# A change to a kernel

A Trainium2 kernel in raw Bass. Each change is traced through the code before it is run; then its result is given, and at the end why.

## The inputs

The reference program's inputs, by name, type and shape:

~~~text
x: float32 [16, 100, 256]
ctx_1024: float32 [16, 361, 256]
mask_Bx1x1xS2_ik0: int32 [16, 1, 1, 361]
mask_BxSxS2_bf0: bool [16, 100, 361]
g_xattn: float32 [2]
g_ffn: float32 [2]
L0_xattn_wq: float32 [256, 256]
L0_xattn_bq: float32 [256]
L0_xattn_wk: float32 [256, 256]
L0_xattn_bk: float32 [256]
L0_xattn_wv: float32 [256, 256]
L0_xattn_bv: float32 [256]
L0_xattn_wo: float32 [256, 256]
L0_xattn_bo: float32 [256]
L0_ffn_w_g: float32 [256, 8]
L0_ffn_c_fc: float32 [8, 256, 1024]
L0_ffn_c_proj: float32 [8, 1024, 256]
L1_xattn_w_qs: float32 [16, 256, 64]
L1_xattn_w_ks: float32 [16, 256, 64]
L1_xattn_w_vs: float32 [16, 256, 64]
L1_xattn_W_o: float32 [256, 1024]
L1_xattn_b_o: float32 [256]
L1_xattn_gamma: float32 [256]
L1_xattn_beta: float32 [256]
L1_ffn_router_w: float32 [256, 8]
L1_ffn_router_b: float32 [8]
L1_ffn_routing_weights: float32 [256, 8]
L1_ffn_W1: float32 [8, 256, 512]
L1_ffn_b1: float32 [8, 512]
L1_ffn_W2: float32 [8, 512, 256]
L1_ffn_b2: float32 [8, 256]
~~~

## The kernel

This version passes the check below. Parts that the changes do not touch are left out, as marked.

~~~python
from contextlib import ExitStack
import concourse.bass as bass
from concourse import mybir
F32 = mybir.dt.float32
F32R = mybir.dt.float32r
I32 = mybir.dt.int32
U32 = mybir.dt.uint32
U8 = mybir.dt.uint8
ALU = mybir.AluOpType
ACT = mybir.ActivationFunctionType
AX = mybir.AxisListType
P = 128
B, S, L, D = 16, 100, 361, 256
H = 16
E = 8
DK = D // P
PAIRS = B // 2
KTS = [(k, min(P, L - k)) for k in range(0, L, P)]
KT_N = len(KTS)
# ... lines 20 to 28 left out
class Counted:
    def __init__(self, nc, name, per, pre=0):
        self.sem, self.per, self.pre = nc.alloc_semaphore(name), per, pre
    def credit(self, eng):
        eng.sem_inc(self.sem, self.per)
    def before(self, k):
        return self.per + k
    def at(self, i, k):
        return self.per + self.pre + i * self.per + k
def wait(eng, counted, i, k):
    value = counted.at(i, k)
# ... lines 40 to 43 left out
        self.sem, self.n = nc.alloc_semaphore(name), 0
# ... lines 45 to 50 left out
class LoopChain:
    def __init__(self, nc, name, per):
        self.sem, self.per, self.n = nc.alloc_semaphore(name), per, 0
# ... lines 54 to 70 left out
class Layer:
    def __init__(self, n, dh, score_scale):
        self.n, self.scale = n, score_scale
        self.width = H * dh
HEADS = 2 * H
PASSES = ((0, 0), (1, 0), (0, 1))
BANKS = 3
LN2 = L + 1
class Units:
    def __init__(self, layer, units, at=None):
        self.units, self.owner, self.split = units, [], []
        self.count, self.splits = {"A": 0, "D": 0}, 0
        for kind, b, t, p in units:
            eng = "A" if kind == "V" and layer.n and (t + p) % 2 else "D"
            self.count[eng] += 1
            self.splits += kind in ("Q", "K")
            self.owner.append((eng, self.count[eng]))
            self.split.append(self.splits)
        self.slots, index = [], 0
        for slot in at or []:
            self.slots.append([(index + m, u) for m, u in enumerate(slot)])
# ... lines 92 to 122 stand in the diff
    ctx = ExitStack()
    def sb(name, shape, dt=F32):
        return ctx.enter_context(nc.sbuf_tensor(nm + name, shape, dt))
    def ps(name):
        return ctx.enter_context(nc.psum_tensor(nm + name, [P, 512], F32))
    W = layer.width
# ... lines 129 to 131 left out
    k_hi, k_lo = (sb(f"keys_{k}", [P, H // 2, LN2], F32R) for k in ("hi", "lo"))
    q_hi, q_lo = (sb(f"queries_{k}", [P, H // 2, 2 * S], F32R) for k in ("hi", "lo"))
    vt = [sb(f"values{s}", [P, KT_N, W]) for s in range(2)]
    raw = [sb(f"mask_raw{s}", [P, L], U8) for s in range(2)]
    bias = [sb(f"mask_bias{s}", [P, L]) for s in range(2)]
    prob = sb("prob", [P, PAIR_PB, KT_N * P])
# ... lines 138 to 161 stand in the diff
    cx_hi = nc.alloc_semaphore(nm + "context_hi")
    cx_ready = [nc.alloc_semaphore(f"{nm}context_ready{s}") for s in range(2)]
    w_in = [nc.alloc_semaphore(f"{nm}w{w}_in") for w in "kv"]
# ... lines 165 to 171 left out
    def lagging(p, by, i):
        k = p - by
        if k >= STEPS or (k < 0 and isinstance(i, int) and i == 0):
            return None
        return (i - 1, k + STEPS) if k < 0 else (i, k)
# ... lines 177 to 181 left out
    def no_outputs(i, part):
        return part == -1 and isinstance(i, int) and i == 0
    def bank_of(u, before):
        return ps_p[(u - n_pre if before else u) % BANKS]
    def units_of(sched, p):
        return sched.slots[p]
    with nc.Block() as block:
        @block.sync
        def _(sp):
# ... lines 191 to 206 left out
        def _(pool):
# ... lines 208 to 243 left out
        def _(pe):
            def project(u, unit, sched, i):
                kind, s, t, p = unit
                before = sched is pre
                bank = bank_of(u, before)
# ... lines 249 to 262 left out
                if kind in ("K", "V"):
                    if before:
                        pe.wait_ge(w_ready, DK if kind == "K" else 2 * DK)
# ... lines 266 to 276 left out
                elif kind == "V":
                    k0 = KTS[t][0]
                    kn = min(P, LN2 - k0)
                    for m, (k, (a, b)) in enumerate((k, ab) for k in range(DK) for ab in PASSES):
                        ins = nc.tensor.matmul(bank[0:kn, :], cx_parts[s][b][:, k, k0:k0 + kn],
                                               w_parts["v"][a][:, k, p * 512:(p + 1) * 512],
                                               start=m == 0, stop=m == DK * len(PASSES) - 1)
                elif kind == "none" or no_outputs(i, p):
                    pe.wait_ge(unit_done.sem, unit_done.at(i, u))
# ... lines 286 to 317 stand in the diff
                    ins = nc.tensor.transpose(ps_t[:, c * S:(c + 1) * S], prob[0:S, k % PAIR_PB, c * P:(c + 1) * P],
# ... lines 319 to 362 stand in the diff
            pe.wait_ge(zeroed, 7)
            for u, unit in enumerate(pre.units):
                project(u, unit, pre, 0)
            for k in taken.values():
                pe.wait_ge(k.sem, k.before(k.pre))
            iterations(pe, steps)
        def take_values(eng, copy, me, u, unit, sched, i):
            kind, s, t, p = unit
# ... lines 371 to 377 stand in the diff
        def _(act):
            def upper(u, unit, sched, i):
                kind, s, t, p = unit
# ... lines 381 to 387 stand in the diff
                if unit[0] in ("Q", "K"):
                    upper(u, unit, sched, i)
                elif sched.owner[u][0] == "A":
                    take_values(act, nc.scalar.copy, "A", u, unit, sched, i)
            def exp(i, r):
                k = r % PAIR_PB
# ... lines 394 to 419 stand in the diff
            for s, w in enumerate("kv"):
                act.wait_ge(w_in[s], 16)
                for k in range(DK):
                    nc.scalar.copy(w_parts[w][0][:, k, :], vt[s][:, k, :]).then_inc(w_hi, 1)
# ... lines 424 to 427 left out
        def _(dve):
            def lower(u, unit, sched, i):
# ... lines 430 to 433 left out
                nc.vector.tensor_tensor(lo[:, t, 0:n], bank_of(u, before)[:, 0:n], hi[:, t, 0:n],
                                        ALU.subtract).then_inc(taken["D"].sem, 1)
            def count_taken(sched, u, i):
                k, units = sched.owner[u][1] - 1, taken["D"]
                dve.wait_ge(units.sem, units.before(k) if sched is pre else units.at(i, k))
                dve.sem_inc(units.sem, 1)
            def take_outputs(u, unit, sched, i):
# ... lines 441 to 445 left out
                bank = bank_of(u, False)
# ... lines 447 to 453 left out
                nc.vector.bn_stats(T["stats"][0:S, bass.ds(b * 6, 6)], row).then_inc(taken["D"].sem, 1)
            def take(u, unit, sched, i):
                if unit[0] in ("Q", "K"):
                    lower(u, unit, sched, i)
                elif unit[0] == "W":
                    take_outputs(u, unit, sched, i)
                elif unit[0] == "none":
                    count_taken(sched, u, i)
                elif sched.owner[u][0] == "D":
                    take_values(dve, nc.vector.tensor_copy, "D", u, unit, sched, i)
            def find_max(i, g):
                s = g // H
                if g % H == 0:
                    dve.wait_ge(biased[s], i + 1)
                dve.wait_ge(scored.sem, scored.at(i, g // 2 + 1))
# ... lines 469 to 475 stand in the diff
            def invert(i, g):
                k = g % PAIR_PB
                dve.wait_ge(exped.sem, exped.at(i, g + 1))
                nc.vector.reciprocal(inv[0:S, k:k + 1], total[0:S, k:k + 1]).then_inc(inverted.sem, 1)
            def norm(i, g):
                k = g % PAIR_PB
                dve.wait_ge(inverted.sem, inverted.at(i, g + 1))
# ... lines 483 to 518 stand in the diff
                for k in range(DK):
                    dve.wait_ge(w_hi, m * DK + k + 1)
                    nc.vector.tensor_tensor(w_parts[w][1][:, k, :], vt[m][:, k, :], w_parts[w][0][:, k, :],
# ... lines 522 to 526 left out
QUADS = 8
QUAD_TURN, QUAD_VALUE = 1, 2
QUAD_PB, QUAD_PT = 8, 8
FIRST_BANKS = 2
FIRST = 4
def first_schedule(last):
# ... lines 533 to 551 stand in the diff
def attention_first(nc, T, D_):
    layer = Layer(0, 16, 0.25)
    nm = "a_"
    ctx = ExitStack()
    def sb(name, shape, dt=F32):
        return ctx.enter_context(nc.sbuf_tensor(nm + name, shape, dt))
    def ps(name):
        return ctx.enter_context(nc.psum_tensor(nm + name, [P, 512], F32))
    cx = [sb(f"context{s}", [P, DK, L]) for s in range(2)]
    k_hi, k_lo = (sb(f"keys_{k}", [P, DK, LN2], F32R) for k in ("hi", "lo"))
    q_hi, q_lo = (sb(f"queries_{k}", [P, DK, 2, 2 * S], F32R) for k in ("hi", "lo"))
    vt = [sb(f"values{s}", [P, KT_N, 2 * D]) for s in range(2)]
    whole = {"Q": sb("whole_queries", [P, 2 * S]), "K": sb("whole_keys", [P, L])}
    parts = [sb(f"query_part{k}", [P, 2 * S], F32R) for k in range(2)]
    raw = [sb(f"mask_raw{s}", [P, L], I32) for s in range(2)]
# ... lines 567 to 576 stand in the diff
    ps_s = [ps(f"ps_s{j}") for j in range(FIRST)]
    ps_t, ps_o = ps("ps_t"), ps("ps_o")
    ps_p = [ps(f"ps_p{k}") for k in range(FIRST_BANKS)]
    full, final = first_schedule(False), first_schedule(True)
    half = QUADS // 2
    pre = Units(layer, [("Q", 0, 0, 0), ("K", 0, 0, 0), ("Q", 0, 1, 0), ("K", 0, 1, 0)]
                + [("V", 0, t, 0) for t in range(KT_N)])
    n_units, n_pre = len(full.units), len(pre.units)
# ... lines 585 to 592 stand in the diff
    out_ready = Counted(nc, nm + "out_ready", 2)
    unit_done = Counted(nc, nm + "unit_done", n_units, n_pre)
    taken = Counted(nc, nm + "taken", n_units, n_pre)
    whole_ready = Counted(nc, nm + "whole_ready", full.splits, pre.splits)
# ... lines 597 to 606 left out
    def lagging(p, by, i):
        k = p - by
        if k >= QUADS or (k < 0 and isinstance(i, int) and i == 0):
            return None
        return (i - 1, k + QUADS) if k < 0 else (i, k)
# ... lines 612 to 616 left out
    def no_outputs(i, part):
        return part == -1 and isinstance(i, int) and i == 0
    def bank_of(u, before):
        return ps_p[(u - n_pre if before else u) % FIRST_BANKS]
# ... lines 621 to 631 left out
    with nc.Block() as block:
        @block.sync
        def _(sp):
# ... lines 635 to 649 left out
        def _(pool):
# ... lines 651 to 666 left out
                    nc.gpsimd.tensor_tensor(k_lo[:, t, 0:L], whole["K"][:, :], k_hi[:, t, 0:L],
                                            ALU.subtract).then_inc(lo_ready.sem, 1)
                    pool.sem_inc(half_lower.sem, 1)
                    return
                nc.gpsimd.tensor_tensor(parts[1][:, :], whole["Q"][:, :], parts[0][:, :],
                                        ALU.subtract).then_inc(half_lower.sem, 1)
# ... lines 673 to 702 left out
        def _(pe):
            def project(u, unit, sched, i):
                kind, s, t, p = unit
                before = sched is pre
                bank = bank_of(u, before)
# ... lines 708 to 713 left out
                else:
                    pe.wait_ge(taken.sem, taken.at(i, back + 1))
# ... lines 716 to 727 left out
                elif kind == "V":
                    k0, kn = KTS[t]
                    for k in range(DK):
                        ins = nc.tensor.matmul(bank[0:kn, 0:D], cx[s][:, k, k0:k0 + kn], T["wv0"][:, k, :],
                                               start=k == 0, stop=k == DK - 1)
                elif no_outputs(i, p):
# ... lines 734 to 744 stand in the diff
                        ins = nc.tensor.matmul(bank[0:S, 0:D], ot[s][:, k, :], T["wo0"][:, k, :],
                                               start=k == 0, stop=k == FIRST - 1)
                ins.then_inc(unit_done.sem, 1)
            def score(i, p, sched, first_one):
                b, t, e = p // half, p % half // 2, p % 2
                made_in = sched if b else full
                def in_sbuf(kind):
                    k = made_in.split[made_in.find(kind, b, t)[0]]
                    pe.wait_ge(lo_ready.sem, lo_ready.at(i, k if b else k - lo_ready.per))
# ... lines 754 to 758 left out
                pe.wait_ge(maxed.sem, maxed.at(i, FIRST * p))
                q = slice(b * S, (b + 1) * S)
                for m, (qs, ks) in enumerate(((q_hi, k_hi), (q_hi, k_lo), (q_lo, k_hi))):
                    for j in range(FIRST):
                        r = slice(32 * j, 32 * j + 32)
                        ins = nc.tensor.matmul(ps_s[j][0:S, 0:LN2], qs[r, t, e, q], ks[r, t, :],
                                               start=m == 0, stop=m == 2, tile_position=(32 * j, 0))
# ... lines 766 to 772 stand in the diff
                                              T["ident"][0:S, 0:S])
                ins.then_inc(turned.sem, 1)
            def value(j, v, sched, first_one):
                b, t, e = v // half, v % half // 2, v % 2
                if v % half == 0:
                    made_in = sched if b else full
                    if b or not first_one:
                        k = max(made_in.find("V", b)) + 1
                        pe.wait_ge(taken.sem, taken.at(j, k - (0 if b else taken.per)))
                    pe.wait_ge(out_ready.sem, out_ready.at(j, b))
                pe.wait_ge(pt_ready.sem, pt_ready.at(j, FIRST * v + FIRST))
                col = v % half * S
# ... lines 785 to 791 left out
                ins.then_inc(valued.sem, 1)
            def steps(i, sched):
                first_one = isinstance(i, int) and i == 0
                for p in range(len(sched.slots)):
                    units = sched.slots[p]
                    if p < QUADS:
# ... lines 798 to 810 stand in the diff
            for u, unit in enumerate(pre.units):
                project(u, unit, pre, 0)
            pe.wait_ge(zeroed, 5)
            pe.wait_ge(taken.sem, taken.before(n_pre))
            pe.wait_ge(lo_ready.sem, lo_ready.before(pre.splits))
            iterations(pe, steps)
        @block.scalar
        def _(act):
            def upper(u, unit, sched, i):
# ... lines 820 to 822 left out
                act.wait_ge(whole_ready.sem, whole_ready.before(k) if before else whole_ready.at(i, k))
                if kind == "K":
                    if not before:
                        act.wait_ge(scored.sem, keys_free(i, s, t))
                    nc.scalar.copy(k_hi[:, t, 0:L], whole["K"][:, :]).then_inc(hi_ready.sem, 1)
# ... lines 828 to 831 left out
                nc.scalar.copy(parts[0][:, :], whole["Q"][:, :]).then_inc(hi_ready.sem, 1)
            def take(units, sched, i):
                for u, unit in units:
                    if unit[0] in ("Q", "K"):
                        upper(u, unit, sched, i)
            def exp(i, r):
# ... lines 838 to 844 stand in the diff
                act.wait_ge(valued.sem, valued.at(j, v + 1 - QUAD_PT // FIRST))
                nc.scalar.copy(pt[:, k % QUAD_PT, :], ps_t[:, 0:KT_N * S]).then_inc(pt_ready.sem, 1)
            def steps(i, sched):
# ... lines 848 to 861 stand in the diff
            iterations(act, steps)
        @block.vector
        def _(dve):
            def make_whole(u, unit, sched, i):
                kind, s, t, p = unit
                before = sched is pre
                bank = bank_of(u, before)
# ... lines 869 to 873 left out
                    ins = nc.vector.tensor_scalar(whole["Q"][:, :], bank[:, 0:2 * S], T["bq_col"][:, t:t + 1], None, ALU.add)
                else:
                    dve.wait_ge(kept[s], 1 if before else i + 2 - s)
                    ins = nc.vector.scalar_tensor_tensor(whole["K"][:, :], bank[:, 0:L], T["bk_col"][:, t:t + 1],
                                                         keep[s][:, :], ALU.add, ALU.mult)
                ins.then_inc(whole_ready.sem, 1)
                dve.wait_ge(whole_ready.sem, whole_ready.before(k) if before else whole_ready.at(i, k))
                dve.sem_inc(taken.sem, 1)
# ... lines 882 to 884 left out
            def take_values(u, unit, sched, i):
# ... lines 886 to 891 left out
                kn = KTS[t][1]
                dst = vt[s][0:kn, t, :].rearrange("p (h d) -> p h d", h=H)[:, :, 0:16]
                nc.vector.tensor_tensor(dst, bank_of(u, before)[0:kn, 0:D].rearrange("p (h d) -> p h d", h=H),
                                        T["bv_row"][0:kn, :].rearrange("p (h d) -> p h d", h=H),
                                        ALU.add).then_inc(taken.sem, 1)
            def take_outputs(u, unit, sched, i):
                kind, s, t, p = unit
                if no_outputs(i, p):
                    dve_own.skip(dve, 2)
                    dve.wait_ge(taken.sem, taken.at(i, u))
                    dve.sem_inc(taken.sem, 1)
                    return
                bank = bank_of(u, False)
# ... lines 905 to 909 left out
                nc.vector.bn_stats(T["stats"][0:S, bass.ds(b * 6, 6)], x).then_inc(taken.sem, 1)
            def take(units, sched, i):
                for u, unit in units:
                    if not no_outputs(i, unit[3]):
                        dve.wait_ge(unit_done.sem, unit_done.before(u + 1) if sched is pre else unit_done.at(i, u + 1))
                    if unit[0] in ("Q", "K"):
# ... lines 916 to 923 stand in the diff
                s = g // H
                if g % H == 0:
                    dve.wait_ge(biased[s], i + 1)
                dve.wait_ge(scored.sem, scored.at(i, g // FIRST + 1))
                dve.wait_ge(turned.sem, turned.at(i, g + 1 - QUAD_PB))
                apart(dve)
                k = g % QUAD_PB
                nc.vector.tensor_tensor_reduce(out=prob[0:S, k, 0:L], in0=ps_s[g % FIRST][0:S, 0:L],
# ... lines 932 to 980 stand in the diff
    ctx.close()
class Norm:
    GROUPS, PER = 4, 4
    def __init__(self, nc, T, nm, ctx, banks):
        self.nc, self.T, self.banks = nc, T, banks
# ... lines 986 to 993 left out
        self.normed = nc.alloc_semaphore(nm + "normed")
# ... lines 995 to 997 left out
        nc, T = self.nc, self.T
# ... lines 999 to 1026 left out
    def turn(self, pe, q, nth):
        nc, T = self.nc, self.T
        pe.wait_ge(self.normed, nth)
        for k in range(DK):
            for j in range(self.PER):
                c = (q * self.PER + j) * D + k * P
                ins = nc.tensor.transpose(self.banks[q * DK + k][:, j * S:(j + 1) * S], T["xn"][0:S, c:c + P],
                                          T["ident"][0:S, 0:S])
            ins.then_inc(self.turned, 1)
# ... lines 1036 to 1039 left out
def normalise(nc, T, nm, z_first, from_x, router):
    with ExitStack() as ctx:
        banks = [ctx.enter_context(nc.psum_tensor(f"{nm}bank{k}", [P, 512], F32)) for k in range(8)]
        norm = Norm(nc, T, nm, ctx, banks)
# ... lines 1044 to 1114 left out
def feed_forward(nc, n, T, D_, out):
    nm = f"f{n}_"
    ctx = ExitStack()
    def sb(name, shape, dt=F32):
        return ctx.enter_context(nc.sbuf_tensor(nm + name, shape, dt))
# ... lines 1120 to 1129 left out
    slot, row, valid = sb("slot", [P, 2, B]), sb("row", [P, 2, B]), sb("valid", [P, 2, B])
# ... lines 1131 to 1134 left out
    before = sb("before", [P, TILES, E])
# ... lines 1136 to 1138 left out
    ps = [ctx.enter_context(nc.psum_tensor(f"{nm}ps{k}", [P, 512], F32)) for k in range(8)]
# ... lines 1140 to 1251 left out
    norm = Norm(nc, T, nm, ctx, ps) if n == 0 else None
# ... lines 1253 to 1267 left out
        nc.tensor.matmul(ps[1][0:S, 0:2 * B * E], T["earlier"][0:S, 0:S], one_hots, start=True, stop=True)
# ... lines 1269 to 1355 left out
                def turn(rows, s, taken_before):
                    pe.wait_ge(rows_in[s], 16 * rows)
                    pe.wait_ge(xt_ready.sem, taken_before)
                    for k in range(DK):
                        for j in range(4):
                            ins = nc.tensor.transpose(ps[k][:, j * P:(j + 1) * P], xe[s][:, j, k * P:(k + 1) * P], T["ident"][:, :])
                    ins.then_inc(x_turned.sem, 1)
# ... lines 1363 to 1542 left out
                def turn(i, s):
                    pe.wait_ge(rows_in[s], 16 * (i + 1))
                    wait(pe, xt_ready, i, s - 1)
                    for k in range(DK):
                        ins = nc.tensor.transpose(ps[s][:, k * P:(k + 1) * P], xe[s][:, k * P:(k + 1) * P], T["ident"][:, :])
                    ins.then_inc(x_turned.sem, 1)
# ... lines 1549 to 1560 left out
                        ins = nc.tensor.transpose(ps[4 + s][:, f * P:(f + 1) * P], hg[s][:, f * P:(f + 1) * P], T["ident"][:, :])
# ... lines 1562 to 1661 left out
def gated_two_layers(nc, a, out):
    ctx = ExitStack()
    def sb(name, shape, dt=F32):
        return ctx.enter_context(nc.sbuf_tensor(name, shape, dt))
    T, D_ = {"apart": Apart(nc)}, dict(a)
# ... lines 1667 to 1670 left out
    T["ident"], T["ones"], T["earlier"] = sb("ident", [P, P]), sb("ones", [P, P]), sb("earlier", [P, P])
# ... lines 1672 to 1813 left out
~~~

## The check

Each version is built for the chip and then run in the instruction-level simulator with its race detector on. The run must end, and the outputs must be finite and agree with the reference within bounds. A version can fail by a data race, a semaphore race, a deadlock, NaN or inf, wrong values, a read of memory that it has not written, or a refusal by the build. The simulator fills memory that was never written with NaN and refuses most reads of bytes that still belong to an earlier tile.

## Change 1, to the kernel above

~~~diff
--- before.py
+++ after.py
@@ -92,31 +92,33 @@
             index += len(slot)
     def find(self, kind, b, t=None):
         return [u for u, x in enumerate(self.units) if x[0] == kind and x[1] == b and t in (None, x[2])]
-STEPS = H
+PAIR_STEPS = H
+STEPS = PAIR_STEPS // 2
 LAG_TURN, LAG_VALUE = 1, 2
-PAIR_PB, PAIR_PT = 8, 4
-SETS = 4
+PAIR_PB, PAIR_PT = 8, 8
 def second_schedule(last):
-    at = [[] for _ in range(STEPS + LAG_VALUE + 3)]
+    layer = Layer(1, 64, 1.0 / 16)
+    at = [[] for _ in range(STEPS + LAG_VALUE + 2)]
+    half = STEPS // 2
+    for p in range(half):
+        at[p] += [("K", 1, 2 * p, 0), ("K", 1, 2 * p + 1, 0)]
     parts = [(t, p) for t in range(KT_N) for p in range(2)]
-    half = STEPS // 2
-    for t in range(half):
-        at[t].append(("K", 1, t, 0))
     for m, (t, p) in enumerate(parts):
-        at[LAG_VALUE + m].append(("V", 1, t, p))
-    at[LAG_VALUE + 1].append(("W", 1, 0, -1))
+        at[(1, 1, 3, 3, 4, 4)[m]].append(("V", 1, t, p))
+    at[LAG_VALUE].append(("W", 1, 0, -1))
+    if last:
+        at[half + LAG_VALUE].append(("W", 0, 0, 0))
+        at[STEPS + LAG_VALUE].append(("W", 1, 0, 0))
+        return Units(layer, [u for slot in at for u in slot], at)
+    for p in range(half):
+        at[half + p] += [("K", 0, 2 * p, 0), ("Q", 0, 2 * p, 0), ("K", 0, 2 * p + 1, 0), ("Q", 0, 2 * p + 1, 0)]
+    for m, (t, p) in enumerate(parts):
+        at[half + (1, 1, 2, 3, 3, 3)[m]].append(("V", 0, t, p))
     at[half + LAG_VALUE].append(("W", 0, 0, 0))
-    if last:
-        at[STEPS + LAG_VALUE + 2].append(("W", 1, 0, 0))
-        return Units(Layer(1, 64, 1.0 / 16), [u for slot in at for u in slot], at)
-    for t in range(half):
-        at[half + t] += [("Q", 0, t, 0), ("K", 0, t, 0)]
-    for m, (t, p) in enumerate(parts):
-        at[half + LAG_VALUE + m].append(("V", 0, t, p))
     at = at[:STEPS]
     for k in range(-sum(len(slot) for slot in at) % BANKS):
         at[k].append(("none", 0, k, 0))
-    return Units(Layer(1, 64, 1.0 / 16), [u for slot in at for u in slot], at)
+    return Units(layer, [u for slot in at for u in slot], at)
 def attention_second(nc, T, D_):
     layer = Layer(1, 64, 1.0 / 16)
     nm = "b_"
@@ -138,24 +140,24 @@
     low, total, inv = (sb(k, [P, PAIR_PB]) for k in ("low", "total", "inv"))
     pt = sb("prob_t", [P, PAIR_PT, KT_N * S])
     ot = [sb(f"out_t{s}", [P, H // 2, S]) for s in range(2)]
-    ps_s = [ps(f"ps_s{e}") for e in range(2)]
+    ps_s = [ps(f"ps_s{k}") for k in range(4)]
     ps_t = ps("ps_t")
-    ps_o = [ps(f"ps_o{k}") for k in range(2)]
+    ps_o = ps_t[:, KT_N * S:KT_N * S + 2 * S]
     ps_p = [ps(f"ps_p{k}") for k in range(BANKS)]
     full, final = second_schedule(False), second_schedule(True)
     half = STEPS // 2
-    pre = Units(layer, [("Q", 0, t, 0) for t in range(half)] + [("K", 0, t, 0) for t in range(half)]
+    pre = Units(layer, [("Q", 0, t, 0) for t in range(H // 2)] + [("K", 0, t, 0) for t in range(H // 2)]
                 + [("V", 0, t, p) for t in range(KT_N) for p in range(2)])
     n_units, n_pre = len(full.units), len(pre.units)
-    scored = Counted(nc, nm + "scored", STEPS)
+    scored = Counted(nc, nm + "scored", PAIR_STEPS)
     maxed = Counted(nc, nm + "maxed", HEADS)
     exped = Counted(nc, nm + "exped", HEADS)
     inverted = Counted(nc, nm + "inverted", HEADS)
     normed = Counted(nc, nm + "normed", HEADS)
     turned = Counted(nc, nm + "turned", HEADS)
     pt_ready = Counted(nc, nm + "pt_ready", HEADS)
-    valued = Counted(nc, nm + "valued", STEPS)
-    out_ready = Counted(nc, nm + "out_ready", STEPS // SETS)
+    valued = Counted(nc, nm + "valued", PAIR_STEPS)
+    out_ready = Counted(nc, nm + "out_ready", STEPS)
     unit_done = Counted(nc, nm + "unit_done", n_units, n_pre)
     taken = {eng: Counted(nc, f"{nm}taken_{eng}", full.count[eng], pre.count[eng]) for eng in "AD"}
     hi_ready = Counted(nc, nm + "hi_ready", full.splits, pre.splits)
@@ -286,32 +288,34 @@
                     pe.sem_inc(unit_done.sem, 1)
                     return
                 else:
-                    pe.wait_ge(out_ready.sem, out_ready.at(i + p, 2 * (s + 1)))
+                    pe.wait_ge(out_ready.sem, out_ready.at(i + p, half * (s + 1)))
                     for k in range(H // 2):
                         ins = nc.tensor.matmul(bank[0:S, 0:D], ot[s][:, k, :], T["wo1"][:, k, :],
                                                start=k == 0, stop=k == H // 2 - 1)
                 ins.then_inc(unit_done.sem, 1)
             def score(i, p, sched, first_one):
-                b, t = p // half, p % half
+                b = p // half
                 made_in = sched if b else full
-                def in_sbuf(kind):
-                    u = made_in.find(kind, b, t)[0]
-                    k = made_in.owner[u][1]
-                    pe.wait_ge(taken["D"].sem, taken["D"].at(i, k if b else k - taken["D"].per))
-                if b == 0 and not first_one:
-                    in_sbuf("Q")
-                if b or not first_one:
-                    in_sbuf("K")
-                pe.wait_ge(maxed.sem, maxed.at(i, 2 * p))
-                q = slice(b * S, (b + 1) * S)
-                for m, (qs, ks) in enumerate(((q_hi, k_hi), (q_hi, k_lo), (q_lo, k_hi))):
-                    for e in range(2):
-                        r = slice(64 * e, 64 * e + 64)
-                        ins = nc.tensor.matmul(ps_s[e][0:S, 0:LN2], qs[r, t, q], ks[r, t, :],
-                                               start=m == 0, stop=m == 2)
-                ins.then_inc(scored.sem, 1)
-            def turn(j, t, e):
-                k = 2 * t + e
+                for g in range(2):
+                    t = 2 * (p % half) + g
+                    def in_sbuf(kind):
+                        u = made_in.find(kind, b, t)[0]
+                        k = made_in.owner[u][1]
+                        pe.wait_ge(taken["D"].sem, taken["D"].at(i, k if b else k - taken["D"].per))
+                    if b == 0 and not first_one:
+                        in_sbuf("Q")
+                    if b or not first_one:
+                        in_sbuf("K")
+                    pe.wait_ge(maxed.sem, maxed.at(i, 4 * p + 2 * g - 2))
+                    q = slice(b * S, (b + 1) * S)
+                    for m, (qs, ks) in enumerate(((q_hi, k_hi), (q_hi, k_lo), (q_lo, k_hi))):
+                        for e in range(2):
+                            r = slice(64 * e, 64 * e + 64)
+                            ins = nc.tensor.matmul(ps_s[2 * g + e][0:S, 0:LN2], qs[r, t, q], ks[r, t, :],
+                                                   start=m == 0, stop=m == 2)
+                    ins.then_inc(scored.sem, 1)
+            def turn(j, v, m):
+                k = 4 * v + m
                 pe.wait_ge(normed.sem, normed.at(j, k + 1))
                 pe.wait_ge(pt_ready.sem, pt_ready.at(j, k))
                 for c in range(KT_N):
@@ -319,44 +323,40 @@
                                               T["ident"][0:S, 0:S])
                 ins.then_inc(turned.sem, 1)
             def value(j, v, sched, first_one):
-                b, t = v // half, v % half
-                group = v // SETS
-                if t == 0:
+                b = v // half
+                if v % half == 0:
                     made_in = sched if b else full
                     for eng in "AD":
                         k = [made_in.owner[u][1] for u in made_in.find("V", b) if made_in.owner[u][0] == eng]
                         if k and (b or not first_one):
                             pe.wait_ge(taken[eng].sem, taken[eng].at(j, max(k) - (0 if b else taken[eng].per)))
-                pe.wait_ge(pt_ready.sem, pt_ready.at(j, 2 * v + 2))
-                if v % SETS == 0:
-                    pe.wait_ge(out_ready.sem, out_ready.at(j, group - 1))
-                col = v % SETS * S
-                for c, (k0, kn) in enumerate(KTS):
-                    for e in range(2):
-                        h = 2 * t + e
-                        ins = nc.tensor.matmul(ps_o[group % 2][64 * e:64 * e + 64, col:col + S],
-                                               vt[b][0:kn, c, h * 64:h * 64 + 64],
-                                               pt[0:kn, (2 * v + e) % PAIR_PT, c * S:(c + 1) * S],
-                                               start=c == 0, stop=c == KT_N - 1)
-                ins.then_inc(valued.sem, 1)
+                pe.wait_ge(out_ready.sem, out_ready.at(j, v))
+                for g in range(2):
+                    t = 2 * v + g
+                    pe.wait_ge(pt_ready.sem, pt_ready.at(j, 2 * t + 2))
+                    for c, (k0, kn) in enumerate(KTS):
+                        for e in range(2):
+                            h = 2 * (t % (H // 2)) + e
+                            ins = nc.tensor.matmul(ps_o[64 * e:64 * e + 64, g * S:(g + 1) * S],
+                                                   vt[b][0:kn, c, h * 64:h * 64 + 64],
+                                                   pt[0:kn, (2 * t + e) % PAIR_PT, c * S:(c + 1) * S],
+                                                   start=c == 0, stop=c == KT_N - 1)
+                    ins.then_inc(valued.sem, 1)
             def steps(i, sched):
                 first_one = isinstance(i, int) and i == 0
                 for p in range(len(sched.slots)):
                     if p < STEPS:
                         score(i, p, sched, first_one)
-                    lag = lagging(p, LAG_VALUE, i)
-                    if lag:
-                        value(*lag, sched, first_one)
+                    behind = lagging(p, LAG_VALUE, i)
+                    if behind:
+                        value(*behind, sched, first_one)
                     lag = lagging(p, LAG_TURN, i)
                     units = units_of(sched, p)
-                    if lag:
-                        turn(*lag, 0)
-                    for u, unit in units[:1]:
-                        project(u, unit, sched, i)
-                    if lag:
-                        turn(*lag, 1)
-                    for u, unit in units[1:]:
-                        project(u, unit, sched, i)
+                    for m in range(4):
+                        if lag:
+                            turn(*lag, m)
+                        for u, unit in units[m:m + 1] if m < 3 else units[m:]:
+                            project(u, unit, sched, i)
             for k in (scored, turned, valued, unit_done):
                 k.credit(pe)
             pe.wait_ge(T["weights_in"][1], T["weights_in_value"][1])
@@ -371,7 +371,7 @@
             before = sched is pre
             eng.wait_ge(unit_done.sem, unit_done.before(u + 1) if before else unit_done.at(i, u + 1))
             if not before:
-                eng.wait_ge(valued.sem, valued.at(i, 0 if s == 1 else half))
+                eng.wait_ge(valued.sem, valued.at(i, 0 if s == 1 else H // 2))
             kn = KTS[t][1]
             copy(vt[s][0:kn, t, p * 512:(p + 1) * 512], bank_of(u, before)[0:kn, :]).then_inc(taken[me].sem, 1)
         @block.scalar
@@ -381,7 +381,7 @@
                 before = sched is pre
                 act.wait_ge(unit_done.sem, unit_done.before(u + 1) if before else unit_done.at(i, u + 1))
                 if not before:
-                    act.wait_ge(scored.sem, scored.at(i, (0 if kind == "K" and s == 1 else half) + t + 1))
+                    act.wait_ge(scored.sem, scored.at(i, (0 if kind == "K" and s == 1 else H // 2) + t + 1))
                 dst, n = (q_hi, 2 * S) if kind == "Q" else (k_hi, L)
                 nc.scalar.copy(dst[:, t, 0:n], bank_of(u, before)[:, 0:n]).then_inc(hi_ready.sem, 1)
             def take(u, unit, sched, i):
@@ -394,26 +394,24 @@
                 act.wait_ge(maxed.sem, maxed.at(i, r + 1))
                 nc.scalar.activation(prob[0:S, k, 0:L], prob[0:S, k, 0:L], ACT.Exp, bias=low[0:S, k:k + 1], scale=-1.0,
                                      accum_out=total[0:S, k:k + 1]).then_inc(exped.sem, 1)
-            def keep_turned(j, t, e):
-                k = 2 * t + e
+            def keep_turned(j, v, m):
+                k = 4 * v + m
                 act.wait_ge(turned.sem, turned.at(j, k + 1))
-                act.wait_ge(valued.sem, valued.at(j, t + 1 - PAIR_PT // 2))
+                act.wait_ge(valued.sem, valued.at(j, k // 2 + 1 - PAIR_PT // 2))
                 nc.scalar.copy(pt[:, k % PAIR_PT, :], ps_t[:, 0:KT_N * S]).then_inc(pt_ready.sem, 1)
             def steps(i, sched):
                 for p in range(len(sched.slots)):
                     lag = lagging(p, LAG_TURN, i)
                     units = units_of(sched, p)
-                    if p < STEPS:
-                        exp(i, 2 * p)
-                    if lag:
-                        keep_turned(*lag, 0)
-                    if p < STEPS:
-                        exp(i, 2 * p + 1)
-                    for args in units[:1]:
-                        take(*args, sched, i)
-                    if lag:
-                        keep_turned(*lag, 1)
-                    for args in units[1:]:
+                    for m in range(4):
+                        if p < STEPS:
+                            exp(i, 4 * p + m)
+                        if lag:
+                            keep_turned(*lag, m)
+                        if m:
+                            for args in units[m - 1:m]:
+                                take(*args, sched, i)
+                    for args in units[3:]:
                         take(*args, sched, i)
             for k in (exped, pt_ready, hi_ready, taken["A"]):
                 k.credit(act)
@@ -469,7 +467,7 @@
                 dve.wait_ge(turned.sem, turned.at(i, g + 1 - PAIR_PB))
                 apart(dve)
                 k = g % PAIR_PB
-                nc.vector.tensor_tensor_reduce(out=prob[0:S, k, 0:L], in0=ps_s[g % 2][0:S, 0:L],
+                nc.vector.tensor_tensor_reduce(out=prob[0:S, k, 0:L], in0=ps_s[g % 4][0:S, 0:L],
                                                in1=bias[s][0:S, :], scale=-layer.scale, scalar=BIG,
                                                op0=ALU.add, op1=ALU.min,
                                                accum_out=low[0:S, k:k + 1]).then_inc(maxed.sem, 1)
@@ -483,36 +481,33 @@
                 nc.vector.tensor_scalar(prob[0:S, k, 0:L], prob[0:S, k, 0:L], inv[0:S, k:k + 1], None,
                                         ALU.mult).then_inc(normed.sem, 1)
             def keep_group(j, v):
-                group = v // SETS
-                b, part = v // half, group % 2
-                dve.wait_ge(valued.sem, valued.at(j, v + 1))
-                if b == 0:
+                b, part = v // half, v % half
+                dve.wait_ge(valued.sem, valued.at(j, 2 * v + 2))
+                if part == 0 and b == 0:
                     dve.wait_ge(unit_done.sem, unit_done.at(j - 1, full.units.index(("W", 0, 0, 0)) + 1))
-                else:
+                elif part == 0:
                     dve.wait_ge(unit_done.sem, unit_done.at(j, full.units.index(("W", 1, 0, -1)) + 1))
-                nc.vector.tensor_copy(ot[b][:, part * SETS:(part + 1) * SETS, :],
-                                      ps_o[group % 2][:, 0:SETS * S].rearrange("p (t s) -> p t s", t=SETS)
-                                      ).then_inc(out_ready.sem, 1)
+                nc.vector.tensor_copy(ot[b][:, 2 * part:2 * part + 2, :],
+                                      ps_o.rearrange("p (t s) -> p t s", t=2)).then_inc(out_ready.sem, 1)
             def steps(i, sched):
                 dve_own.begin(i)
                 for p in range(len(sched.slots)):
+                    units = units_of(sched, p)
+                    g = 4 * p
                     if p < STEPS:
-                        find_max(i, 2 * p)
-                        find_max(i, 2 * p + 1)
-                        invert(i, 2 * p)
-                    lag = lagging(p, LAG_VALUE, i)
-                    if lag and lag[1] % SETS == SETS - 1:
-                        keep_group(*lag)
-                    if p < STEPS:
-                        norm(i, 2 * p)
-                        invert(i, 2 * p + 1)
-                    units = units_of(sched, p)
-                    for args in units[:1]:
-                        take(*args, sched, i)
-                    if p < STEPS:
-                        norm(i, 2 * p + 1)
-                    for args in units[1:]:
-                        take(*args, sched, i)
+                        for m in range(4):
+                            find_max(i, g + m)
+                        invert(i, g)
+                    behind = lagging(p, LAG_VALUE, i)
+                    if behind:
+                        keep_group(*behind)
+                    for m in range(4):
+                        if p < STEPS:
+                            norm(i, g + m)
+                            if m < 3:
+                                invert(i, g + m + 1)
+                        for args in units[m:m + 1] if m < 3 else units[m:]:
+                            take(*args, sched, i)
             for k in (maxed, inverted, normed, out_ready, taken["D"]):
                 k.credit(dve)
             for m, w in enumerate("kv"):
@@ -533,19 +528,17 @@
     layer = Layer(0, 16, 0.25)
     at = [[] for _ in range(QUADS + QUAD_VALUE + 3)]
     half = QUADS // 2
-    at[0].append(("R", 1, 0, -1))
-    at[1] += [("K", 1, 0, 0), ("V", 1, 0, 0)]
+    at[1].append(("K", 1, 0, 0))
     at[2].append(("W", 1, 0, -1))
-    at[3] += [("K", 1, 1, 0), ("V", 1, 1, 0)]
-    at[half] += [("V", 1, 2, 0), ("R", 0, 0, 0)]
+    at[3] += [("K", 1, 1, 0), ("V", 1, 0, 0)]
+    at[4] += [("V", 1, 1, 0), ("V", 1, 2, 0)]
     at[half + QUAD_VALUE].append(("W", 0, 0, 0))
     if last:
-        at[QUADS].append(("R", 1, 0, 0))
         at[QUADS + QUAD_VALUE].append(("W", 1, 0, 0))
         return Units(layer, [u for slot in at for u in slot], at)
-    at[5] += [("K", 0, 0, 0), ("V", 0, 0, 0), ("Q", 0, 0, 0)]
-    at[6].append(("V", 0, 1, 0))
-    at[7] += [("K", 0, 1, 0), ("Q", 0, 1, 0), ("V", 0, 2, 0)]
+    at[5] += [("Q", 0, 0, 0), ("K", 0, 0, 0)]
+    at[6].append(("V", 0, 0, 0))
+    at[7] += [("K", 0, 1, 0), ("V", 0, 1, 0), ("V", 0, 2, 0), ("Q", 0, 1, 0)]
     at = at[:QUADS]
     assert sum(len(slot) for slot in at) % FIRST_BANKS == 0
     return Units(layer, [u for slot in at for u in slot], at)
@@ -567,10 +560,7 @@
     bias = [sb(f"mask_bias{s}", [P, L]) for s in range(2)]
     keep = [sb(f"mask_keep{s}", [P, L]) for s in range(2)]
     prob = sb("prob", [P, QUAD_PB, KT_N * P])
-    low = sb("low", [P, QUAD_PB])
-    total, inv = (sb(k, [P, HEADS]) for k in ("total", "inv"))
-    inv_wide = sb("inv_wide", [P, 2 * D])
-    scale_t = [sb(f"scale_t{s}", [P, FIRST, S]) for s in range(2)]
+    low, total, inv = (sb(k, [P, QUAD_PB]) for k in ("low", "total", "inv"))
     pt = sb("prob_t", [P, QUAD_PT, KT_N * S])
     ot = [sb(f"out_t{s}", [P, FIRST, S]) for s in range(2)]
     lin = sb("lin", [P, D])
@@ -585,8 +575,8 @@
     scored = Counted(nc, nm + "scored", QUADS)
     maxed = Counted(nc, nm + "maxed", HEADS)
     exped = Counted(nc, nm + "exped", HEADS)
-    inverted = Counted(nc, nm + "inverted", 2)
-    widened = Counted(nc, nm + "widened", 2)
+    inverted = Counted(nc, nm + "inverted", HEADS // 2)
+    normed = Counted(nc, nm + "normed", HEADS)
     turned = Counted(nc, nm + "turned", HEADS)
     pt_ready = Counted(nc, nm + "pt_ready", HEADS)
     valued = Counted(nc, nm + "valued", QUADS)
@@ -734,11 +724,6 @@
                     pe.wait_ge(unit_done.sem, unit_done.at(i, u))
                     pe.sem_inc(unit_done.sem, 1)
                     return
-                elif kind == "R":
-                    pe.wait_ge(widened.sem, widened.at(i + p, s + 1))
-                    for k in range(FIRST):
-                        ins = nc.tensor.transpose(bank[:, k * S:(k + 1) * S], inv_wide[0:S, k * P:(k + 1) * P],
-                                                  T["ident"][0:S, 0:S])
                 else:
                     pe.wait_ge(out_ready.sem, out_ready.at(i + p, s + 1))
                     for k in range(FIRST):
@@ -766,7 +751,7 @@
                 ins.then_inc(scored.sem, 1)
             def turn(j, v, m):
                 k = FIRST * v + m
-                pe.wait_ge(exped.sem, exped.at(j, k + 1))
+                pe.wait_ge(normed.sem, normed.at(j, k + 1))
                 pe.wait_ge(pt_ready.sem, pt_ready.at(j, k))
                 for c in range(KT_N):
                     ins = nc.tensor.transpose(ps_t[:, c * S:(c + 1) * S], prob[0:S, k % QUAD_PB, c * P:(c + 1) * P],
@@ -798,13 +783,22 @@
                         score(i, p, sched, first_one)
                     lag = lagging(p, QUAD_TURN, i)
                     behind = lagging(p, QUAD_VALUE, i)
+                    if lag:
+                        turn(*lag, 0)
+                    for u, unit in units[:1]:
+                        project(u, unit, sched, i)
+                    if lag:
+                        turn(*lag, 1)
                     if behind:
                         value(*behind, sched, first_one)
-                    for m in range(FIRST):
-                        if lag:
-                            turn(*lag, m)
-                        for u, unit in units[m:m + 1] if m < FIRST - 1 else units[m:]:
-                            project(u, unit, sched, i)
+                    if lag:
+                        turn(*lag, 2)
+                    for u, unit in units[1:2]:
+                        project(u, unit, sched, i)
+                    if lag:
+                        turn(*lag, 3)
+                    for u, unit in units[2:]:
+                        project(u, unit, sched, i)
             for k in (scored, turned, valued, unit_done):
                 k.credit(pe)
             pe.wait_ge(T["weights_in"][0], T["weights_in_value"][0])
@@ -838,7 +832,7 @@
                 k = r % QUAD_PB
                 act.wait_ge(maxed.sem, maxed.at(i, r + 1))
                 nc.scalar.activation(prob[0:S, k, 0:L], prob[0:S, k, 0:L], ACT.Exp, bias=low[0:S, k:k + 1], scale=-1.0,
-                                     accum_out=total[0:S, r:r + 1]).then_inc(exped.sem, 1)
+                                     accum_out=total[0:S, k:k + 1]).then_inc(exped.sem, 1)
             def keep_turned(j, v, m):
                 k = FIRST * v + m
                 act.wait_ge(turned.sem, turned.at(j, k + 1))
@@ -848,14 +842,21 @@
                 for p in range(len(sched.slots)):
                     units = sched.slots[p]
                     lag = lagging(p, QUAD_TURN, i)
-                    for m in range(FIRST):
-                        if p < QUADS:
-                            exp(i, FIRST * p + m)
-                        if lag:
-                            keep_turned(*lag, m)
-                        if m:
-                            take(units[m - 1:m], sched, i)
-                    take(units[FIRST - 1:], sched, i)
+                    if lag:
+                        keep_turned(*lag, 0)
+                    if p < QUADS:
+                        exp(i, FIRST * p)
+                        exp(i, FIRST * p + 1)
+                    if lag:
+                        keep_turned(*lag, 1)
+                    if p < QUADS:
+                        exp(i, FIRST * p + 2)
+                        exp(i, FIRST * p + 3)
+                    take(units[:1], sched, i)
+                    if lag:
+                        keep_turned(*lag, 2)
+                        keep_turned(*lag, 3)
+                    take(units[1:], sched, i)
             for k in (exped, pt_ready, hi_ready):
                 k.credit(act)
             take(list(enumerate(pre.units)), pre, 0)
@@ -916,8 +917,6 @@
                         make_whole(u, unit, sched, i)
                     elif unit[0] == "W":
                         take_outputs(u, unit, sched, i)
-                    elif unit[0] == "R":
-                        take_scales(u, unit, sched, i)
                     else:
                         take_values(u, unit, sched, i)
             def find_max(i, g):
@@ -932,49 +931,46 @@
                                                in1=bias[s][0:S, :], scale=-layer.scale, scalar=BIG,
                                                op0=ALU.add, op1=ALU.min,
                                                accum_out=low[0:S, k:k + 1]).then_inc(maxed.sem, 1)
-            def invert(i, b):
-                dve.wait_ge(exped.sem, exped.at(i, H * (b + 1)))
-                r = slice(H * b, H * (b + 1))
-                nc.vector.reciprocal(inv[0:S, r], total[0:S, r]).then_inc(inverted.sem, 1)
-                dve.wait_ge(inverted.sem, inverted.at(i, b + 1))
-                nc.vector.tensor_copy(inv_wide[0:S, :].rearrange("p (h d) -> p h d", h=H),
-                                      inv[0:S, r].unsqueeze(2).to_broadcast((S, H, 32))).then_inc(widened.sem, 1)
-            def take_scales(u, unit, sched, i):
-                kind, s, t, p = unit
-                if no_outputs(i, p):
-                    dve.wait_ge(taken.sem, taken.at(i, u))
-                    dve.sem_inc(taken.sem, 1)
-                    return
-                nc.vector.tensor_copy(scale_t[s][:, :, :].rearrange("p t s -> p (t s)"),
-                                      bank_of(u, False)[:, 0:FIRST * S]).then_inc(taken.sem, 1)
+            def invert(i, g):
+                k = g % QUAD_PB
+                dve.wait_ge(exped.sem, exped.at(i, g + 2))
+                nc.vector.reciprocal(inv[0:S, k:k + 2], total[0:S, k:k + 2]).then_inc(inverted.sem, 1)
+            def norm(i, g):
+                k = g % QUAD_PB
+                if g % 2 == 0:
+                    dve.wait_ge(inverted.sem, inverted.at(i, g // 2 + 1))
+                nc.vector.tensor_scalar(prob[0:S, k, 0:L], prob[0:S, k, 0:L], inv[0:S, k:k + 1], None,
+                                        ALU.mult).then_inc(normed.sem, 1)
             def keep_group(j, v):
                 b = v // half
                 dve.wait_ge(valued.sem, valued.at(j, v + 1))
                 w = ("W", 0, 0, 0) if b == 0 else ("W", 1, 0, -1)
                 dve.wait_ge(unit_done.sem, unit_done.at(j - 1 if b == 0 else j, full.units.index(w) + 1))
-                if b == 0:
-                    dve.wait_ge(taken.sem, taken.at(j, full.units.index(("R", 0, 0, 0)) + 1))
-                elif isinstance(j, int) and j == PAIRS - 1:
-                    dve.wait_ge(taken.sem, taken.at(j, final.units.index(("R", 1, 0, 0)) + 1))
-                else:
-                    dve.wait_ge(taken.sem, taken.at(j + 1, full.units.index(("R", 1, 0, -1)) + 1))
-                nc.vector.tensor_tensor(ot[b][:, :, :], ps_o[:, 0:FIRST * S].rearrange("p (t s) -> p t s", t=FIRST),
-                                        scale_t[b][:, :, :], ALU.mult).then_inc(out_ready.sem, 1)
+                nc.vector.tensor_copy(ot[b][:, :, :], ps_o[:, 0:FIRST * S].rearrange("p (t s) -> p t s", t=FIRST)
+                                      ).then_inc(out_ready.sem, 1)
             def steps(i, sched):
                 dve_own.begin(i)
                 for p in range(len(sched.slots)):
                     units = sched.slots[p]
+                    g = FIRST * p
                     if p < QUADS:
                         for m in range(FIRST):
-                            find_max(i, FIRST * p + m)
-                    ended = lagging(p, QUAD_TURN, i)
-                    if ended and ended[1] % half == half - 1:
-                        invert(ended[0], ended[1] // half)
+                            find_max(i, g + m)
+                        invert(i, g)
+                    take(units[:1], sched, i)
                     behind = lagging(p, QUAD_VALUE, i)
                     if behind and behind[1] % half == half - 1:
                         keep_group(*behind)
-                    take(units, sched, i)
-            for k in (maxed, inverted, widened, out_ready, taken, whole_ready):
+                    if p < QUADS:
+                        norm(i, g)
+                        norm(i, g + 1)
+                        invert(i, g + 2)
+                    take(units[1:2], sched, i)
+                    if p < QUADS:
+                        norm(i, g + 2)
+                        norm(i, g + 3)
+                    take(units[2:], sched, i)
+            for k in (maxed, inverted, normed, out_ready, taken, whole_ready):
                 k.credit(dve)
             take(list(enumerate(pre.units)), pre, 0)
             iterations(dve, steps)
~~~

### Trace

1. Diff in order.
- Second layer: `STEPS` becomes 8, the new `PAIR_STEPS` is 16 and `PAIR_PT` becomes 8. The unit schedule is rebuilt.
- PSUM: `ps_s` goes from 2 to 4 banks. `ps_o` stops being two banks and becomes columns 300 to 499 of `ps_t`.
- Counters: `scored` and `valued` have period 16, `out_ready` has period 8. W waits become `half * (s + 1)`.
- Tensor queue: `score`, `turn`, `value` and `steps` handle four heads a step.
- Scalar and Vector queues: the `H // 2` waits, `keep_turned`, `find_max`, `keep_group` and both `steps` follow.
- First layer: the R units, `inv_wide`, `scale_t` and `widened` go. `norm` and `normed` return, `inverted` has period 16, and the schedule and three step loops are reordered.

2. Second schedule. The full one has 8 K1, 6 V1, 2 W, 8 K0, 8 Q0 and 6 V0 units, which is 38. `-38 % 3` is 1, so one "none" makes 39, a multiple of `BANKS`. Slot 0 is K,K,none. Slot 1 is K,K,V,V. Slot 2 is K,K,W. Slot 7 has seven units. The final schedule has no "none", so `full.units.index(("W", 1, 0, -1)) + 1` is 10 where the final unit count would be 9. Is that a hang? Unit 10 of the final schedule lies in slot 3, and the waiting `keep_group(j, 4)` runs in step 6. It only waits for a little more, so it is harmless.

3. Operand reuse in the second layer. K1 with t=0,1 in slot 0 waits `scored` 1 and 2, which step 0 gives. K0 t=6,7 in slot 7 waits 8+7 and 8+8, given by step 7. V1 in slot 1 waits `valued.at(i, 0)`. The last value of the previous pair, `lagging(1, 2, i) = (i-1, 7)`, is issued earlier in step 1. V0 in slot 5 waits `valued` 8, and `value(3)` in step 5 brings that count. These close.

4. Score banks. At p=0, g=0 the wait is `maxed.at(i, -2)`, so heads 28 and 29 of the previous pair have left banks 0 and 1. At g=1 the wait is `maxed.at(i, 0)`, freeing banks 2 and 3. At p=7 the waits are 26 and 28. The heads read from `ps_s[g % 4]` agree. The bank total is 4+1+3 = 8, so PSUM fits.

5. `pt` and `prob` slots. `keep_turned` with k=8 waits `valued` 1, the pair that used slots 0 and 1. At k=31 it waits 12, whose last pair is heads 22 and 23, the old tenants. `find_max` g waits `turned` g-7, which frees `prob` slot g%8. Each is right.

6. Is there a cycle in the second layer? In step p, Tensor issues scores, then `value(p-2)`, then turns of p-1 interleaved with units. `value(p-2)` needs `out_ready` p-2, the copy `keep_group(p-3)` that Vector makes in step p-1. It also needs `pt_ready` 4(p-2)+4, made by Scalar in step p-1. Scalar's `exp` m+1 precedes its unit m, and Vector's `invert(g+m+1)` precedes its unit m. W1 in slot 2 needs `out_ready` 8 of the former pair, copied in step 1. W0 in slot 6 needs 4, copied in step 5. The final W in slot 10 needs 8, copied in step 9. No cycle appears in the printed lines.

7. The shared bank, Tensor against Vector. The lines are `ps_o = ps_t[:, KT_N * S:KT_N * S + 2 * S]`, the transpose into `ps_t[:, c * S:(c + 1) * S]`, and the Vector copy from `ps_o`. Bytes are disjoint: 0 to 1199 and 1200 to 1999 of one 2 KiB bank. Is anything ordering a transpose after the copy? Take p=2 of a pair. Tensor issues `value(0)`, raising `valued` to 2, then `turn(1, 0)` with k=4. That turn waits `normed` 5 and `pt_ready` 4. Norm 4 belongs to Vector's step 1, and `pt_ready` 4 was already demanded by `value(0)`. Vector's `keep_group(0)` waits `valued` 2 and reads all 128 partitions. Its `out_ready` increment is awaited only by `value(1)` in step 3 (W0 wants 4). So `turn(1, 0)` can write the bank while Vector reads it.

8. The Trainium skill's page on PSUM says a Tensor write and a Vector read of one bank and quadrant at once raise `PSUM_COLLISION` even at disjoint columns, and that guarding must be by bank and quadrant. Both accesses here span all four quadrants. The two wake together on the end of the value matmuls, so they meet in ordinary timing unless Vector is late.

9. Tensor against Scalar. After `turn(v, 3)` Scalar copies `ps_t[:, 0:300]` for head 4v+3. In the next step `value(v)` with g=0 waits only `pt_ready` 4v+2; `turn(v, 3)` itself had waited 4v+3. The fourth copy, number 4v+4, may still be reading as `value` writes columns 300 to 399. Scalar against Vector is also open: `keep_turned(1, 0)` may read during `keep_group(0)`, with no semaphore between them.

10. Do sums suffer from sharing flags? `start=c == 0` clears the bits of its bank and quadrants, but the group's c=0,1,2 are issued without a transpose between them. The two e halves are in different quadrants. Finished data is not cleared. The sequence itself is sound numerically.

11. First layer schedule: 1+1+2+2+2+2+4 = 14 units, even as the assertion asks. K1 t=0 in slot 1 follows scores 0,1; K1 t=1 in slot 3 follows scores 2,3. V1 ends in slot 4, before `value(4)` in step 6. V0 starts in slot 6, after `value(3)` in step 5. The Q0 and K0 slots 5 and 7 follow scores 5 and 7.

12. First layer chain. `invert(i, g)` waits `exped` g+2 and increments once for two heads: 16 a pair, equal to `HEADS // 2`. `norm` waits `g // 2 + 1`, and the odd head follows it. `turn` now waits `normed`, so the transpose reads the scaled row. Reuse of `total` column k is held through `normed`, `turned`, `find_max` and `maxed`. Scalar's exps 0,1 precede the awaited `invert`, and exps 2,3 precede `invert(g+2)`. `ps_o` there is its own bank, with `out_ready.at(j, b)` guarding it. The split-buffer waits in lines 869 to 884 are left out.

13. Space: second-layer `pt` grows by 4 x 300 x 4 = 4800 bytes; the total cannot be formed from the printed lines. `ps_o` is already an access pattern, so slicing and `ps_o.rearrange` fit it. New operand dtypes are fp32.

14. Weighing. Counts, schedules and byte-level reuse close. The unordered accesses to one PSUM bank in the second layer do not: the transpose against the Vector copy comes first in weight, then the value write against the Scalar copy. The forecast is a data race by bank conflict. The doubt is whether the detector compares banks or only bytes; compared by bytes alone, the version would likely pass.

Verdict before the run: it fails with a data race (chance of passing: 32 in 100).

### Result

The version failed with a data race.

~~~text
PsumBankConflict: PSUM bank conflict (core 0): Activation READ(b_ps_t) and the earlier PE WRITE(b_ps_t) both use PSUM bank 4, partitions 0-31, and nothing orders them: the earlier instruction is PE instruction #4091 and engine Activation is only synchronized with PE instructions through #4072.
Prior Instruction I-6438 :  PE Matmult wait:S[b_pt_ready]>=34 out=[dt.float32@b_ps_t_set+300:[[512, 64], [1, 100]]] in=[dt.float32@b_prob_t_set:[[2400, 128], [1, 100]], dt.float32@b_values0_set:[[3072, 128], [1, 64]]] start_tensor_calc=True stop_tensor_calc=False tile_size=(128, 64) tile_position=(0, 0) 
Current Instruction I-8574 : ACT TensorCopy wait:S[b_valued]>=14 out=[dt.float32@b_prob_t_set+900:[[2400, 128], [1, 300]]] in=[dt.float32@b_ps_t_set:[[512, 128], [1, 300]]]  update:S[b_pt_ready]++1
~~~

## Trying a fix

Step 9 found it: `pt_ready` >= 34 is `value(0)` with g=0, writing column 300; the Activation copy with `valued` >= 14 is head 3's `keep_turned`. Activation has synchronized with PE only through #4072, before #4091. A repair must fence each handover, including step 7's `keep_group` against `turn`.

~~~diff
--- before.py
+++ after.py
@@ -317,4 +317,6 @@
             def turn(j, v, m):
                 k = 4 * v + m
+                if m == 0:
+                    pe.wait_ge(out_ready.sem, out_ready.at(j, v))
                 pe.wait_ge(normed.sem, normed.at(j, k + 1))
                 pe.wait_ge(pt_ready.sem, pt_ready.at(j, k))
@@ -334,5 +336,5 @@
                 for g in range(2):
                     t = 2 * v + g
-                    pe.wait_ge(pt_ready.sem, pt_ready.at(j, 2 * t + 2))
+                    pe.wait_ge(pt_ready.sem, pt_ready.at(j, 4 * v + 4))
                     for c, (k0, kn) in enumerate(KTS):
                         for e in range(2):
~~~

All four Scalar copies now end before `value` writes the bank, and `keep_group(v - 1)` ends before `turn(v, 0)`; later Scalar copies follow through `turned`. The new risk is a deadlock, but `keep_group` needs only `invert(i, g)` and older work, and Scalar's `exp(4p)` precedes its turned copies. No count or space changes. What remains is a hidden second fault in left-out waits, the SBUF total or the first layer, so passing is likely but not certain. Chance of passing: 80 in 100.

The patched version passed the check.

The run confirms that the two waits clear the reported conflict and bring no deadlock in the simulator; the patched version was not run on a chip. The patch cures the fault, giving up the overlap of the first sums with the fourth Scalar copy and of the next transposes with the Vector copy. The wait in `turn` was not tested alone. "needs only `invert(i, g)` and older work" is false: `keep_group` also waits for `valued` from the same step's `value`, issued before `turn`.

## Why change 1 failed

The deciding rule is on the Trainium skill's PSUM page: accesses by two engines to one bank and quadrant must be ordered, whatever the columns. Before the change, `ps_o` had two banks of its own, and `pt_ready.at(j, k)` guarded `ps_t`.

That page measured a Tensor write against a ScalarE read at disjoint columns: error 1004 and mostly wrong data read. On a chip the failing version would end in error, and the copied probabilities might be wrong, if the two overlap (not run).

The trace in hindsight. Step 9 decided it: "`value(v)` with g=0 waits only `pt_ready` 4v+2" is the reported pair at v=0.

Step 14 is false in "the transpose against the Vector copy comes first in weight". The message names the value write against Scalar's fourth copy, and that write is issued before `keep_group(0)` can pass its wait for `valued`.

Step 7's pair and step 9's Scalar against Vector reads were real but not reported. In the patched version `turn` waits for `out_ready` at m=0, which puts the transposes, and through `turned` the Scalar copies, after the Vector copy.

Step 14's doubt is settled: the checker compares banks, not only bytes. Step 12 left the split-buffer waits to omitted lines.

To carry over. When an accumulator moves into free columns of a PSUM bank already in use, check every pair of engines that use the same quadrant of that bank for a semaphore order, including the last copy that a "two are ready" wait does not cover.
